# A change to a kernel

A Trainium2 kernel in raw Bass. Each change is traced through the code before it is run; then its result is given, and at the end why.

## The inputs

The reference program's inputs, by name, type and shape:

~~~text
L0_attn_hidden_states: float32 [8, 512, 128]
L0_attn_Wq: float32 [128, 256]
L0_attn_Wk: float32 [128, 256]
L0_attn_Wv: float32 [128, 128]
L0_attn_Wo: float32 [128, 128]
L0_ffn_Wg: float32 [128, 512]
L0_ffn_bg: float32 [512]
L0_ffn_Wu: float32 [128, 512]
L0_ffn_bu: float32 [512]
L0_ffn_Wd: float32 [512, 128]
L0_ffn_bd: float32 [128]
L0_ffn_Wq: float32 [128, 512]
L0_ffn_keys: float32 [4, 64, 2, 64]
L0_ffn_down_embed: float32 [512, 128]
L0_ffn_up_embed: float32 [512, 128]
L1_attn_norm1_w: float32 [128]
L1_attn_norm2_w: float32 [128]
L1_attn_in_proj_w: float32 [128, 512]
L1_attn_in_proj_b: float32 [512]
L1_attn_conv_w: float32 [256, 1, 3]
L1_attn_conv_b: float32 [256]
L1_attn_dt_w: float32 [256, 64]
L1_attn_dt_b: float32 [64]
L1_attn_bp_w: float32 [256, 64]
L1_attn_bp_b: float32 [64]
L1_attn_cp_w: float32 [256, 64]
L1_attn_cp_b: float32 [64]
L1_attn_s2i_w: float32 [64, 256]
L1_attn_s2i_b: float32 [256]
L1_attn_D_param: float32 [256]
L1_attn_out_w: float32 [256, 128]
L1_attn_out_b: float32 [128]
L1_attn_gate_w: float32 [128, 4]
L1_attn_gate_b: float32 [4]
L1_attn_e_w1: float32 [4, 128, 512]
L1_attn_e_b1: float32 [4, 512]
L1_attn_e_w2: float32 [4, 512, 128]
L1_attn_e_b2: float32 [4, 128]
L1_ffn_Wqkv: float32 [6, 128, 3072]
L1_ffn_q_scale: float32 [6, 64]
L1_ffn_k_scale: float32 [6, 64]
L1_ffn_Wo: float32 [6, 1024, 128]
L1_ffn_ln_g: float32 [6, 128]
L1_ffn_ln_b: float32 [6, 128]
L1_ffn_W1: float32 [6, 128, 682]
L1_ffn_b1: float32 [6, 682]
L1_ffn_W2: float32 [6, 341, 128]
L1_ffn_b2: float32 [6, 128]
~~~

## The kernel

This version passes the check below. Parts that the changes do not touch are left out, as marked.

~~~python
from contextlib import ExitStack
import numpy as np
import concourse.bass as bass
from concourse import mybir
from concourse.alu_op_type import AluOpType as ALU
ACT = mybir.ActivationFunctionType
F32 = mybir.dt.float32
F32R = mybir.dt.float32r
BF16 = mybir.dt.bfloat16
AX = mybir.AxisListType
P = 128
SEQS, SEQ = 8, 512
TILE = 128
# ... lines 14 to 17 left out
WIN = 32
# ... lines 19 to 30 left out
JOBS = 8
H_QK = 0
H_V = H_QK + JOBS * 2 * P
H_P = H_V + HEADS * DH
H_END = H_P + 4
PIECES = 4
# ... lines 37 to 45 left out
class Turn:
    def __init__(self, layer, seq, per_layer):
        self.layer, self.seq, self.per_layer = layer, seq, per_layer
        self.first = isinstance(layer, int) and layer == 0 and seq == 0
    def value(self, per, n):
        return self.layer * (self.per_layer * per) + (self.seq * per + n)
class Signal:
    def __init__(self, sem, per=0, primed=0):
        self.sem, self.per, self.primed, self.n = sem, per, primed, 0
    def prime(self):
        assert self.primed
        return self.sem, 1
    def up(self):
        self.n += 1
        return self.sem, 1
    def nth(self, n, turn=0):
        if isinstance(turn, Turn):
            value = turn.value(self.per, n + self.primed)
        else:
            value = turn * self.per + (n + self.primed) if self.per else n
        assert not isinstance(value, int) or value > 0
        return self.sem, value
    def last(self, turn=0):
# ... lines 69 to 71 left out
def network(nc, xf, wh_dram, wt_dram, tab_dram, const, depth, seqs):
    with ExitStack() as ctx:
        def sb(name, shape, dt=F32):
            return ctx.enter_context(nc.sbuf_tensor("c_" + name, shape, dt))
# ... lines 76 to 78 left out
        WH = sb("WH", [P, H_V], F32R)
        WL = sb("WL", [P, H_V], F32R)
# ... lines 81 to 85 left out
        xh = sb("xh", [P, 2, SEQ], F32R)
        xl = sb("xl", [P, 2, SEQ], F32R)
# ... lines 88 to 105 left out
        stage = sb("stage", [P, 2, SEQ])
        S = ctx.enter_context(nc.psum_tensor("c_S", [P, 2, 2, 512], F32))
# ... lines 108 to 113 left out
        wh_in = [sig(f"wh_in{i}") for i in range(2)]
# ... lines 115 to 120 left out
        layer_done = sig("layer_done", 2, 2)
        scales = sig("scales", 1)
        split = sig("split", 2 * PIECES)
        shifted = sig("shifted", 2)
        projected = sig("projected", 2 * JOBS)
        squared = sig("squared", 2 * JOBS)
        prods = sig("prods", 2 * JOBS)
        added = sig("added", JOBS)
        summed = sig("summed", JOBS)
        logs = sig("logs", JOBS)
        rinvs = sig("rinvs", JOBS)
        rotated = sig("rotated", JOBS)
        finished = sig("finished", JOBS)
        perm = [sig(f"perm{j}", 128) for j in range(JOBS)]
# ... lines 135 to 163 left out
        def job(n, now, nxt):
            return (n - 2) % NS, nxt if n >= 2 else now
        def job_before(n, now, nxt):
            return (n - 3) % NS, nxt if n >= 3 else now
        def job_finished(n, now, nxt):
            return (n - 4) % NS, nxt if n >= 4 else now
        def v_unit(n, now, nxt):
            return (n + 3) % NS, nxt if n >= 5 else now
# ... lines 172 to 177 left out
        def turns(eng, step):
            def one(now, nxt, prev, new=None, fresh=False):
                for n in range(NS):
                    step(n, now, nxt, prev, new, fresh)
            def at(l, s):
                return Turn(l, s, seqs)
            for n in range(2, NS):
                step(n, None, at(0, 0), None, None, False)
            one(at(0, 0), at(0, 1), None)
            with eng.Fori(0, depth - 1) as l:
                for s in range(1, seqs - 1):
                    one(at(l, s), at(l, s + 1), at(l, s - 1))
                one(at(l, seqs - 1), at(l + 1, 0), at(l, seqs - 2), new=l + 1)
                one(at(l + 1, 0), at(l + 1, 1), at(l, seqs - 1), fresh=True)
            l = depth - 1
            for s in range(1, seqs):
                one(at(l, s), at(l, s + 1) if s + 1 < seqs else None, at(l, s - 1))
            for n in range(NS):
                step(n, None, None, at(l, seqs - 1), None, False)
        with nc.Block() as block:
            @block.sync
            def _(sp):
                def heads_of(layer):
                    return wh_dram[bass.ds(layer, 1)].rearrange("a p c -> (a p) c") if not isinstance(layer, int) else wh_dram[layer]
                def permute(j, turn):
                    side, sub, kind = j // 4, j % 4 // 2, j % 2
                    sp.wait_ge(*finished.nth(j + 1, turn))
                    for c in range(2):
                        for r in range(2):
                            for half in range(2):
                                i, to = HALF * (2 * c + r), 64 * r + HALF * half
                                sp.dma_start(QK[to:to + HALF, side, kind, 2 * sub + c, :], F[i:i + HALF, kind, half, :]).then_inc(perm[j].sem, 16)
                def shift_values(side, part, turn):
                    v = 4 * side + 2 * part
                    sp.wait_ge(*v_put.nth(v + 2, turn))
                    lo, hi = (0, 3) if part == 0 else (3, 7)
                    for r in range(2):
                        a, b = slice(64 * r, 64 * r + WIN), slice(64 * r + WIN, 64 * r + KEYS)
                        sp.dma_start(VE[a, side, lo:hi, :], VO[b, side, lo:hi, :]).then_inc(ve_in[2 * side + part].sem, 16)
                        sp.dma_start(VE[b, side, lo:hi, :], VO[a, side, lo + 1:hi + 1, :]).then_inc(ve_in[2 * side + part].sem, 16)
                def load_piece(k, layer):
                    if k >= 2:
                        sp.wait_ge(*split.nth(2 * (k - 2) + 2, Turn(layer, 0, 1)))
                    sp.dma_start(stage[:, k % 2, :], heads_of(layer)[:, H_QK + 512 * k:H_QK + 512 * k + 512]).then_inc(wh_in[k % 2].sem, 16)
                def load_values(side, layer):
                    sp.dma_start(WV[:, side, :], heads_of(layer)[:, H_V + VS * side:H_V + VS * side + VS]).then_inc(wv_in[side].sem, 16)
                def load_scales(layer):
                    sp.dma_start(WN[:, :], heads_of(layer)[:, H_P:]).then_inc(wp_in.sem, 16)
                def load_tail(layer, lo, hi, done, *free):
                    w = wt_dram[bass.ds(layer, 1)].rearrange("a p c -> (a p) c") if not isinstance(layer, int) else wt_dram[layer]
                    for f in free:
                        sp.wait_ge(*f)
                    sp.dma_start(WT[:, lo:hi], w[:, lo:hi]).then_inc(done.sem, 16)
                def step(n, now, nxt, prev, new, fresh):
                    jf, tf = job_finished(n, now, nxt)
                    v, tv = v_unit(n, now, nxt)
                    if tf:
                        permute(jf, tf)
                    if v % 2 and tv:
                        shift_values(v // 4, v % 4 // 2, tv)
                    if new is not None:
                        if n == 0:
                            load_scales(new)
                            load_piece(0, new)
                            load_piece(1, new)
                        if n == 2:
                            sp.wait_ge(*v_done.nth(4, now))
                            load_values(0, new)
                            load_piece(2, new)
                        if n == 4:
                            load_piece(3, new)
                        if n == 5:
                            sp.wait_ge(*v_done.nth(8, now))
                            load_values(1, new)
                    if fresh:
                        if n == 3:
                            load_tail(now.layer, T_O, T_1, wo_in, wo_done.nth(PAIRS, prev))
                        if n == 7:
                            load_tail(now.layer, T_1, T_END, wf_in, layer_done.nth(2, prev))
                for k in range(2):
                    load_piece(k, 0)
                load_scales(0)
                sp.dma_start(base[:, :, :, :], tab_dram).then_inc(base_in.sem, 16)
                for side in range(SIDES):
                    load_values(side, 0)
                for k in range(2, PIECES):
                    load_piece(k, 0)
                load_tail(0, T_O, T_1, wo_in)
                load_tail(0, T_1, T_END, wf_in)
                turns(sp, step)
# ... lines 268 to 273 stand in the diff
                    nc.gpsimd.tensor_tensor(p, p, rs[:, n % 2, :].unsqueeze(2).broadcast_to([P, HS, KEYS]), ALU.mult).then_inc(*p_ready.up())
                def add_squares(j, turn):
                    pool.wait_ge(*squared.nth(2 * j + 2, turn))
                    nc.gpsimd.tensor_tensor(sq[:, 0], sq[:, 0], sq[:, 1], ALU.add).then_inc(*added.up())
                def rotate(j, turn):
                    pool.wait_ge(*prods.nth(2 * j + 2, turn))
                    if j >= 2:
                        pool.wait_ge(*perm[j - 2].nth(128, turn))
                    elif not turn.first:
                        pool.wait_ge(*perm[j - 2 + JOBS].nth(0, turn))
                    nc.gpsimd.tensor_tensor(F[:, j % 2], tAB[:, j % 2, 0], tAB[:, j % 2, 1], ALU.add).then_inc(*rotated.up())
                def step(n, now, nxt, prev, new, fresh):
                    j, tj = job(n, now, nxt)
# ... lines 287 to 296 stand in the diff
                def square(j, half, turn):
                    act.wait_ge(*prods.nth(2 * j + half + 1, turn))
                    if j or not turn.first:
                        act.wait_ge(*(added if half else summed).nth(j, turn))
                    nc.scalar.activation(sq[:, half], (PB if half else PA)[:, :], ACT.Square).then_inc(*squared.up())
                def inverse_norm(j, turn):
                    act.wait_ge(*summed.nth(j + 1, turn))
                    nc.scalar.activation(lnr[:, :], PD[:, :], ACT.Ln, bias=col["tiny"], scale=float(2 ** LN_SHIFT)).then_inc(*logs.up())
                    act.wait_ge(*logs.nth(j + 1, turn))
                    nc.scalar.activation(PD[:, :], lnr[:, :], ACT.Exp, bias=col["shift"], scale=-0.5).then_inc(*rinvs.up())
                def exp(n, turn):
                    act.wait_ge(*maxed.nth(n + 1, turn))
                    if n >= 2 or not turn.first:
                        act.wait_ge(*pt_done.nth(n - 1, turn))
                        act.wait_ge(*rs_ready.nth(n - 1, turn))
                    for i in range(HS):
                        c, r = i // 2, i % 2
                        e = nc.scalar.activation(Pb[:, n % 2, i, :], S[:, n % 2, r, c * KEYS:(c + 1) * KEYS], ACT.Exp,
                                                 bias=nb[:, n % 2, r * PS + c:r * PS + c + 1], scale=1.0, accum_out=sums[:, n % 2, i:i + 1])
                    e.then_inc(*exps.up())
                def out_copy(n, turn):
                    side, i = divmod(n, TILES)
                    act.wait_ge(*pv_done.nth(n + 1, turn))
                    if i == 0 and not turn.first:
                        act.wait_ge(*wo_done.nth(PS * side + PS - PAIRS, turn))
                    nc.scalar.activation(OT[:, PS * side:PS * side + PS, :, 2 * i:2 * i + 2, :].rearrange("p c e j q -> p e c (j q)"),
                                         S[:, n % 2, :, 0:PS * KEYS].rearrange("p e (c k) -> p e c k", c=PS), ACT.Copy).then_inc(*po_copied.up())
                def norm_squares(turn):
                    act.wait_ge(*cen_done.nth(1, turn))
                    nc.scalar.activation(csq[:, :], PC[:, :], ACT.Square).then_inc(*csq_ready.up())
                def norm_root(turn):
                    act.wait_ge(*var_done.nth(1, turn))
                    nc.scalar.activation(csq[:, :], S[:, 1, 1, :], ACT.Ln, bias=col["eps5"]).then_inc(*lnv.up())
                    act.wait_ge(*lnv.nth(1, turn))
                    nc.scalar.activation(rstd[:, :], csq[:, :], ACT.Exp, scale=-0.5).then_inc(*rstd_ready.up())
                def gate_copy(c, turn):
                    m = FCH[c][1]
                    act.wait_ge(*g_done.nth(c + 1, turn))
                    nc.scalar.activation(hh[0:m, c], PC[0:m, :], ACT.Copy).then_inc(*g_copied.up())
                def gates(turn):
                    act.wait_ge(*g_copied.nth(3, turn))
                    for c, (_, m) in enumerate(FCH):
                        nc.scalar.activation(hh[0:m, c], hh[0:m, c], ACT.Gelu, bias=par("b1", 3 + c)[0:m, :]).then_inc(*gelus.up())
                    nc.scalar.preload_act_table_set("natural_log_exp_and_others")
                def step(n, now, nxt, prev, new, fresh):
                    j, tj = job(n, now, nxt)
                    jb, tb = job_before(n, now, nxt)
                    m, tm = back(n, 1, now, prev)
                    if tb and not (prev and n == 6):
                        square(jb, 0, tb)
                        square(jb, 1, tb)
                    if now:
                        exp(n, now)
                    if prev and n == 5:
                        gate_copy(1, prev)
                    if tm:
                        out_copy(m, tm)
                    if tb:
                        inverse_norm(jb, tb)
                    if prev and n == 2:
                        norm_squares(prev)
                    if prev and n == 3:
                        norm_root(prev)
                    if prev and n == 4:
                        gate_copy(0, prev)
                    if prev and n == 5:
                        gate_copy(2, prev)
                        if tj:
                            square(j, 0, tj)
                            square(j, 1, tj)
                        gates(prev)
                nc.scalar.preload_act_table_set("natural_log_exp_and_others")
                act.wait_ge(*zeroed.nth(1))
                turns(act, step)
            @block.tensor
            def _(pe):
                def proj(j, half, turn, bank):
                    c = H_QK + j * 2 * P + half * P
                    w, x = slice(c, c + P), turn.seq % 2
                    nc.tensor.matmul(bank[:, :], WH[:, w], xh[:, x], start=True, stop=False)
                    nc.tensor.matmul(bank[:, :], WL[:, w], xh[:, x], start=False, stop=False)
                    nc.tensor.matmul(bank[:, :], WH[:, w], xl[:, x], start=False, stop=True).then_inc(*projected.up())
                def first(j, turn):
                    if j == 0:
                        pe.wait_ge(*shifted.nth(2, turn))
                    if turn.seq == 0 and j % 2 == 0:
                        pe.wait_ge(*split.nth(j + 2, Turn(turn.layer, 0, 1)))
                    if j or not turn.first:
# ... lines 385 to 392 left out
                def sumsq(j, turn):
                    pe.wait_ge(*added.nth(j + 1, turn))
                    if j or not turn.first:
                        pe.wait_ge(*finished.nth(j, turn))
                    nc.tensor.matmul(PD[:, :], ones_head, sq[:, 0], start=True, stop=True).then_inc(*summed.up())
                def v_proj(v, turn, j, tj):
                    side, i = divmod(v, TILES)
                    if tj:
                        pe.wait_ge(*squared.nth(2 * j, tj))
                    elif v == 5:
                        pe.wait_ge(*squared.nth(2 * JOBS, turn))
                    if turn.seq == 0 and i == 0:
                        pe.wait_ge(wv_in[side].sem, turn.layer * 16 + 16)
                    at = turn.seq * (SEQ + 1) + i * TILE
                    for a in range(2):
                        for r in range(2):
                            mm = nc.tensor.matmul(PB[64 * r:64 * r + 64, a * VR:(a + 1) * VR], xf[:, at + KEYS * a:at + KEYS * a + KEYS],
                                                  WV[:, side, r * VR:(r + 1) * VR], start=True, stop=True)
                    mm.then_inc(*v_done.up())
                def scores(n, turn):
                    side, i = divmod(n, TILES)
                    if n >= 2 or not turn.first:
# ... lines 415 to 434 left out
                def values(n, turn):
# ... lines 436 to 439 left out
                    pe.nop(nofuse=True)
# ... lines 441 to 448 left out
                def out_proj(p, turn):
                    if p == 0:
                        pe.wait_ge(wo_in.sem, turn.layer * 16 + 16)
                        pe.wait_ge(*layer_done.nth(0, turn))
                    pe.wait_ge(*po_copied.nth(TILES * (p // PS + 1), turn))
                    for e in range(2):
                        w = (T_X if e else T_O) + p * P
                        mm = nc.tensor.matmul(PC[:, 256 * e:256 * e + 256], WT[:, w:w + P], OT[:, p, e].rearrange("p j q -> p (j q)"),
                                              start=p == 0 and e == 0, stop=p == PAIRS - 1, skip_group_check=True)
                    mm.then_inc(*wo_done.up())
                def centre(turn):
                    pe.wait_ge(*x1_ready.nth(2, turn))
                    nc.tensor.matmul(PC[:, :], const.cen, x1s[:, 0:SEQ], start=True, stop=True).then_inc(*cen_done.up())
                def variance(turn, now):
                    if now:
                        pe.wait_ge(*exps.nth(4, now))
                    pe.wait_ge(*csq_ready.nth(1, turn))
                    nc.tensor.matmul(S[:, 1, 1, :], ones_mean, csq[:, :], start=True, stop=True).then_inc(*var_done.up())
                def gate(c, turn):
                    f, m = FCH[c]
                    if c == 0:
                        pe.wait_ge(wf_in.sem, turn.layer * 16 + 16)
                        pe.wait_ge(*xn_ready.nth(1, turn))
                    else:
                        pe.wait_ge(*g_copied.nth(c, turn))
                    nc.tensor.matmul(PC[0:m, :], WT[:, T_1 + FF + f:T_1 + FF + f + m], xn[:, :], start=True, stop=True).then_inc(*g_done.up())
                def value(c, turn):
                    f, m = FCH[c]
                    if c == 0:
                        pe.wait_ge(*g_copied.nth(3, turn))
                    else:
                        pe.wait_ge(*h_ready.nth(c, turn))
                    nc.tensor.matmul(PC[0:m, :], WT[:, T_1 + f:T_1 + f + m], xn[:, :], start=True, stop=True).then_inc(*u_done.up())
                def outer(turn):
                    pe.wait_ge(*h_ready.nth(3, turn))
                    for c, (_, m) in enumerate(FCH):
                        mm = nc.tensor.matmul(PC[:, :], WT[0:m, T_2 + c * P:T_2 + (c + 1) * P], hh[0:m, c], start=c == 0, stop=c == 2,
                                              skip_group_check=True)
                    mm.then_inc(*w2_done.up())
                def step(n, now, nxt, prev, new, fresh):
                    j, tj = job(n, now, nxt)
                    jb, tb = job_before(n, now, nxt)
                    v, tv = v_unit(n, now, nxt)
                    m, tm = back(n, 1, now, prev)
                    if now:
                        scores(n, now)
                    if tm:
                        if prev and n == 4:
                            pe.wait_ge(*lnv.nth(1, prev))
                        values(m, tm)
                    if tv:
                        v_proj(v, tv, j, tj)
                    if prev:
                        if n < 2:
                            out_proj(4 * n, prev)
                            out_proj(4 * n + 1, prev)
                        if n == 5:
                            gate(1, prev)
                        if n == 6:
                            value(0, prev)
                        if n == 7:
                            value(2, prev)
                    if tj:
                        first(j, tj)
                    if tb:
                        sumsq(jb, tb)
                    if tj:
                        second(j, tj, v, tv)
                    if prev:
                        if n < 2:
                            out_proj(4 * n + 2, prev)
                            out_proj(4 * n + 3, prev)
                        if n == 2:
                            centre(prev)
                        if n == 3:
                            variance(prev, now)
                        if n == 4:
                            gate(0, prev)
                        if n == 5:
                            gate(2, prev)
                        if n == 7:
                            outer(prev)
                    if now:
                        turn_probs(n, now)
                    if prev and n == 6:
                        value(1, prev)
# ... lines 535 to 547 stand in the diff
                    if j == 0 and not half and turn.seq == 0:
                        dve.wait_ge(*scales.nth(1, Turn(turn.layer, 0, 1)))
                    dve.wait_ge(*projected.nth(2 * j + half + 1, turn))
                    if j >= 2:
                        dve.wait_ge(*rotated.nth(j - 1, turn))
                    elif not turn.first:
                        dve.wait_ge(*rotated.nth(j - 1, turn))
                    nc.vector.scalar_tensor_tensor(out=tAB[:, kind, half], in0=bank[:, :].unsqueeze(1).broadcast_to([P, 2, SEQ]),
                                                   scalar=WP[:, 2 * kind + half:2 * kind + half + 1], in1=table, op0=ALU.mult, op1=ALU.mult)\
                        .then_inc(*prods.up())
                def finish(j, turn):
                    dve.wait_ge(*rotated.nth(j + 1, turn))
                    dve.wait_ge(*rinvs.nth(j + 1, turn))
                    nc.vector.scalar_tensor_tensor(out=F[:, j % 2], in0=PD[:, :].unsqueeze(1).broadcast_to([P, 2, SEQ]), scalar=1.0 / NORM_MIN,
                                                   in1=F[:, j % 2], op0=ALU.min, op1=ALU.mult).then_inc(*finished.up())
                def v_copy(v, turn):
                    side, i = divmod(v, TILES)
                    dve.wait_ge(*v_done.nth(v + 1, turn))
                    if i == 0 and not turn.first:
                        dve.wait_ge(*pv_done.nth(TILES * side + TILES - NS, turn))
                    nc.vector.tensor_copy(VO[:, side, 2 * i:2 * i + 2, :].rearrange("p j c -> p (j c)"), PB[:, :]).then_inc(*v_put.up())
                def row_max(n, turn):
                    dve.wait_ge(*s_done.nth(n + 1, turn))
                    nc.vector.tensor_reduce(nb[:, n % 2].rearrange("p (r c) -> p r c", r=2),
                                            S[:, n % 2, :, 0:PS * KEYS].rearrange("p r (c k) -> p r c k", c=PS),
                                            AX.X, ALU.max, negate=True).then_inc(*maxed.up())
                def inv_sum(n, turn):
                    dve.wait_ge(*exps.nth(n + 1, turn))
                    if n >= 2 or not turn.first:
                        dve.wait_ge(*p_ready.nth(n - 1, turn))
                    nc.vector.reciprocal(rs[:, n % 2], sums[:, n % 2]).then_inc(*rs_ready.up())
                def pt_copy(n, turn):
                    dve.wait_ge(*pt_done.nth(n + 1, turn))
                    if n or not turn.first:
                        dve.wait_ge(*pv_done.nth(n, turn))
                    nc.vector.tensor_copy(PTs[:, :, :].rearrange("p c q -> p (c q)"), S[:, n % 2, 0, :]).then_inc(*pt_copied.up())
                HALVES = ((slice(0, 64), 0), (slice(64, P), 1))
                def in_order(a):
                    return a.rearrange("p (e j q) -> p j e q", e=2, q=WIN)
                def residual(turn):
                    dve.wait_ge(*wo_done.nth(PAIRS, turn))
                    at = turn.seq * (SEQ + 1)
                    for rows, skew in HALVES:
                        nc.vector.tensor_tensor(x1s[rows, skew:skew + SEQ].rearrange("p (j e q) -> p j e q", e=2, q=WIN), in_order(PC[rows, :]),
                                                xf[rows, at + skew:at + skew + SEQ].rearrange("p (j e q) -> p j e q", e=2, q=WIN), ALU.add)\
                            .then_inc(*x1_ready.up())
                def scale(turn):
                    dve.wait_ge(*rstd_ready.nth(1, turn))
                    nc.vector.scalar_tensor_tensor(out=xn[:, :], in0=PC[:, :], scalar=par("g"), in1=rstd[:, :],
                                                   op0=ALU.mult, op1=ALU.mult).then_inc(*xnorm.up())
                    dve.wait_ge(*xnorm.nth(1, turn))
                    nc.vector.tensor_scalar(xn[:, :], xn[:, :], par("b"), None, ALU.add).then_inc(*xn_ready.up())
                def hidden(c, turn):
                    m = FCH[c][1]
                    dve.wait_ge(*u_done.nth(c + 1, turn))
                    dve.wait_ge(*gelus.nth(c + 1, turn))
                    nc.vector.scalar_tensor_tensor(out=hh[0:m, c], in0=PC[0:m, :], scalar=par("b1", c)[0:m, :],
                                                   in1=hh[0:m, c], op0=ALU.add, op1=ALU.mult).then_inc(*h_ready.up())
                def finish_turn(turn):
                    dve.wait_ge(*w2_done.nth(1, turn))
                    at = turn.seq * (SEQ + 1)
# ... lines 609 to 630 stand in the diff
                        finish(jf, tf)
                    if prev and n == 2:
                        residual(prev)
                    if prev and n == 4:
                        scale(prev)
                    if prev and n == 7:
# ... lines 637 to 646 stand in the diff
                        hidden(2, prev)
                    if tj:
                        products(j, 1, tj)
                    if now:
# ... lines 651 to 668 stand in the diff
A_Q = 0
A_K = A_Q + HEADS * 64
A_V = A_K + HEADS * 64
A_O = A_V + P
A_G = A_O + 4 * P
A_U = A_G + 512
A_D = A_U + 512
A_DOWN = A_D + 512
A_UP = A_DOWN + 512
A_WQT = A_UP + 512
A_KEYS = A_WQT + 512
A_BG = A_KEYS + 256
A_BU = A_BG + 4
A_BD = A_BU + 4
A_SEL = A_BD + 1
A_SPR = A_SEL + P
A_EPS = A_SPR + 4 * P
A_LOWQ = A_EPS + 4
A_LOWK = A_LOWQ + 1
A_END = A_LOWK + 1
BIG = 1e30
TOP = 8
ROUTED = (1, 6, 11)
SPAN = {0: 0, 1: 512, 3: 896, 2: 1024}
SPANS = 1280
def level0(nc, x, w_dram, const, seqs):
    with ExitStack() as ctx:
        def sb(name, shape, dt=F32):
            return ctx.enter_context(nc.sbuf_tensor("a_" + name, shape, dt))
        def sig(name, per=0, primed=0):
            return Signal(ctx.enter_context(nc.semaphore("a_" + name)), per, primed)
        ident, ones_mean, ones_head, col = const.ident, const.mean, const.head, const.col
        W = sb("W", [P, A_END])
        Wsim = sb("Wsim", [P, 512])
        cen = sb("cen", [P, SEQ])
        csq = sb("csq", [P, SEQ])
        rstd = sb("rstd", [P, SEQ])
        xn = sb("xn", [P, SEQ])
        QS = sb("QS", [P, HEADS // 2, SEQ], F32R)
        KS = sb("KS", [P, HEADS // 2, SEQ], F32R)
        high = sb("high", [P, 2, SEQ], F32R)
        V = sb("V", [P, TILES, HEADS, 32])
        AT = sb("AT", [P, 2, SPANS])
        sim = sb("sim", [P, TILES, 8, 64])
        sg = sb("sg", [P, TILES, 512])
        m8 = sb("m8", [P, 8, TOP])
        cand = sb("cand", [P, 4, TOP, TOP])
        c8 = sb("c8", [P, 4, TOP])
        nmax = sb("nmax", [P, 4])
        dlt = sb("dlt", [P, 4, TOP])
        ex8 = sb("ex8", [P, 4, TOP])
        Z = sb("Z", [P, 4])
        rZ = sb("rZ", [P, 4])
        penx = sb("penx", [P, 4, TOP])
        peny = sb("peny", [P, 4, 64])
        xm = sb("xm", [P, 4, TOP])
        ym = sb("ym", [P, 4, 64])
        D = sb("D", [P, 4, TOP, 64])
        E = sb("E", [P, 4, 512])
        pacc = sb("pacc", [P, 512])
        tot = sb("tot", [P, 1])
        rest = sb("rest", [P, 1])
        M = sb("M", [P, TILES, 512])
        MT = sb("MT", [P, 4, SEQ])
        rden = sb("rden", [P, SEQ])
        U = sb("U", [P, 4, SEQ])
        gs = sb("gs", [P, 4, SEQ])
        hT = gs
        sgate = csq
        B = ctx.enter_context(nc.psum_tensor("a_B", [P, 8, 512], F32))
        PD = 31 * TILES
        w_in = sig("w_in")
        ones_set = sig("ones_set")
        gathered = sig("gathered", 1)
        folded = sig("folded")
        wsim_ready = sig("wsim_ready")
        out_done = sig("out_done", 1, 1)
        mean_done = sig("mean_done", 1)
        centred = sig("centred", 1)
        squared = sig("squared", 1)
# ... lines 749 to 785 left out
        with nc.Block() as block:
            @block.sync
            def _(sp):
                sp.dma_start(W[:, :], w_dram).then_inc(w_in.sem, 16)
            @block.gpsimd
            def _(pool):
# ... lines 792 to 796 left out
                with pool.Fori(0, seqs) as turn:
# ... lines 798 to 806 left out
            def _(act):
# ... lines 808 to 827 left out
                def body(turn, following):
# ... lines 829 to 865 left out
                    if following is not None:
# ... lines 867 to 871 left out
                    if following is not None:
# ... lines 873 to 882 left out
                with act.Fori(0, seqs - 1) as turn:
                    body(turn, turn + 1)
                body(seqs - 1, None)
            @block.tensor
            def _(pe):
                pe.wait_ge(w_in.sem, 16)
# ... lines 889 to 900 left out
                def body(turn, following):
# ... lines 902 to 960 left out
                    def up(c):
                        if c >= 2:
                            pe.wait_ge(*h_ready.nth(c - 1, turn))
                        nc.tensor.matmul(B[:, 4 + c % 2, :], W[:, A_U + c * P:A_U + (c + 1) * P], xn[:, :], start=True, stop=True).then_inc(*up_done.up())
# ... lines 965 to 978 left out
                    if following is not None:
# ... lines 980 to 984 left out
                    if following is not None:
# ... lines 986 to 1004 left out
                with pe.Fori(0, seqs - 1) as turn:
                    body(turn, turn + 1)
                body(seqs - 1, None)
            @block.vector
            def _(dve):
                def centre(turn):
                    dve.wait_ge(*mean_done.nth(1, turn))
                    nc.vector.tensor_tensor(cen[:, :], x[:, bass.ds(turn * SEQ, SEQ)], B[:, 0, :], ALU.subtract).then_inc(*centred.up())
# ... lines 1013 to 1066 left out
                def body(turn, following):
# ... lines 1068 to 1089 left out
                    def divide(g):
                        dve.wait_ge(*den_done.nth(g + 1, turn))
                        nc.vector.tensor_tensor(U[:, g, :], U[:, g, :], B[:, 7 - g % 2, :], ALU.mult).then_inc(*o_ready.up())
# ... lines 1093 to 1101 left out
                    divide(0)
                    divide(1)
                    gate(2)
                    gate(3)
                    if following is not None:
                        centre(following)
                    divide(2)
                    divide(3)
                    if following is not None:
# ... lines 1111 to 1122 left out
                with dve.Fori(0, seqs - 1) as turn:
                    body(turn, turn + 1)
                body(seqs - 1, None)
# ... lines 1126 to 1142 left out
def level1(nc, x, xf, s1, w_dram, const, seqs):
    with ExitStack() as ctx:
        def sb(name, shape, dt=F32):
            return ctx.enter_context(nc.sbuf_tensor("b_" + name, shape, dt))
# ... lines 1147 to 1157 left out
        S = [STATES, SEQ]
# ... lines 1159 to 1211 left out
        with nc.Block() as block:
            @block.sync
            def _(sp):
                sp.dma_start(W[:, :], w_dram).then_inc(w_in.sem, 16)
            @block.gpsimd
            def _(pool):
# ... lines 1218 to 1220 left out
                nc.gpsimd.memset(xf[:, :].rearrange("p (s t) -> p s t", s=seqs)[:, :, 0:1], 0.0).then_inc(*zeroed.up())
                pool.wait_ge(*xf_ready.nth(0))
                pool.wait_ge(*zeroed.nth(2))
                with pool.Fori(0, seqs) as turn:
                    xf_ready.n = 0
                    pool.wait_ge(*xn_ready.nth(1, turn))
                    nc.gpsimd.tensor_copy(xf[0:64, bass.ds(turn * (SEQ + 1), SEQ)], xn[0:64, :]).then_inc(*xf_ready.up())
                    nc.gpsimd.tensor_copy(xf[64:P, bass.ds(turn * (SEQ + 1) + 1, SEQ)], xn[64:P, :]).then_inc(*xf_ready.up())
                    xf_ready.full()
            @block.scalar
            def _(act):
                nc.scalar.preload_act_table_set("natural_log_exp_and_others")
                act.wait_ge(w_in.sem, 16)
                with act.Fori(0, seqs) as turn:
# ... lines 1235 to 1237 left out
                    def inverse_root(out, ln_out, src, eps, n):
                        act.wait_ge(*sums.nth(n, turn))
                        nc.scalar.activation(ln_out, src, ACT.Ln, bias=eps).then_inc(*lnd.up())
# ... lines 1241 to 1275 left out
            def _(pe):
                pe.wait_ge(w_in.sem, 16)
                with pe.Fori(0, seqs) as turn:
# ... lines 1279 to 1341 left out
            def _(dve):
                nc.vector.memset(rz[:, :], 0.0).then_inc(*out_done.prime())
                dve.wait_ge(w_in.sem, 16)
                dve.wait_ge(*zeroed.nth(2))
                TT, STT, TSC = nc.vector.tensor_tensor, nc.vector.scalar_tensor_tensor, nc.vector.tensor_scalar
                with dve.Fori(0, seqs) as turn:
# ... lines 1348 to 1352 left out
                    TT(cen[:, :], x[:, bass.ds(turn * SEQ, SEQ)], B[:, 0, :], ALU.subtract).then_inc(*cen_ready.up())
# ... lines 1354 to 1381 left out
                    TT(yc[:, :], y[:, :], B[0:STATES, 3, :], ALU.subtract).then_inc(*cen_ready.up())
# ... lines 1383 to 1411 left out
                    TT(ls[:, :].rearrange("p (t e) -> p t e", t=TILES), lt, mxl[:, :].unsqueeze(2).broadcast_to([P, TILES, EXPERTS]), ALU.subtract).then_inc(*ls_ready.up())
# ... lines 1413 to 1445 left out
COLS = {"tiny": 2.0 ** -64, "shift": LN_SHIFT / 2 * float(np.log(2.0)), "eps5": 1e-5, "eps6": 1e-6}
# ... lines 1447 to 1467 left out
def result(nc, x_kept, s1_kept, xf, out_dram, seqs):
    with ExitStack() as ctx:
        def sb(name):
            return ctx.enter_context(nc.sbuf_tensor("d_" + name, [P, seqs * SEQ], F32))
# ... lines 1472 to 1474 left out
        loads = [ctx.enter_context(nc.semaphore(f"d_load{i}")) for i in range(seqs)]
        gates, prod, total, stored = sig("silu"), sig("product"), sig("total"), sig("stored")
        part = [slice(i * SEQ, (i + 1) * SEQ) for i in range(seqs)]
        with nc.Block() as block:
            @block.scalar
            def _(act):
                for i in range(seqs):
                    at = i * (SEQ + 1)
                    nc.scalar.activation(g[0:64, part[i]], xf[0:64, at:at + SEQ], ACT.Silu).then_inc(*gates.up())
                    nc.scalar.activation(g[64:P, part[i]], xf[64:P, at + 1:at + 1 + SEQ], ACT.Silu).then_inc(*gates.up())
            @block.vector
            def _(dve):
                for i in range(seqs):
# ... lines 1488 to 1493 left out
            def _(sp):
                for i in range(seqs):
                    sp.dma_start(s1[:, part[i]], s1_kept[:, part[i]]).then_inc(loads[i], 16)
                    sp.dma_start(x[:, part[i]], x_kept[:, part[i]]).then_inc(loads[i], 16)
                for i in range(seqs):
                    sp.wait_ge(*total.nth(i + 1))
                    sp.dma_start(out_dram[:, part[i]], g[:, part[i]]).then_inc(stored.sem, 16)
                sp.wait_ge(stored.sem, 16 * seqs)
def program(nc, x_dram, wa, wb, wh, wt, tab, c32_dram, out_dram):
    with ExitStack() as ctx:
        def sb(name, shape, dt=F32, at=ctx):
            return at.enter_context(nc.sbuf_tensor(name, shape, dt))
        xf = sb("xf", [P, SEQS * (SEQ + 1)])
# ... lines 1507 to 1512 left out
        with ExitStack() as early:
            x = sb("x", [P, SEQS * SEQ], at=early)
# ... lines 1515 to 1526 left out
            s1 = sb("s1", [P, SEQS * SEQ], at=early)
            level1(nc, x, xf, s1, wb, const, SEQS)
            keep(nc, [(x_kept, x[:, :]), (s1_kept, s1[:, :])])
        network(nc, xf, wh, wt, tab, const, DEPTH, SEQS)
        result(nc, x_kept, s1_kept, xf, out_dram, SEQS)
# ... lines 1532 to 1573 left out
    before = np.tril(np.ones((EXPERTS, EXPERTS)), -1).reshape(1, -1)
# ... lines 1575 to 1588 left out
def pack_network(d):
# ... lines 1590 to 1595 left out
    qk = qkv[:, :, 0:2 * n].reshape(DEPTH, P, 2, JOBS // 2, 4, 2, HALF)
    H[:, :, H_QK:H_QK + 2 * n] = qk.transpose(0, 1, 3, 2, 5, 4, 6).reshape(DEPTH, P, 2 * n)
# ... lines 1598 to 1601 left out
    for at, order in ((T_O, wo), (T_X, wo[:, :, ::-1])):
        T[:, :, at:at + n] = order.reshape(DEPTH, PAIRS, P, P).transpose(0, 2, 1, 3).reshape(DEPTH, P, n)
# ... lines 1604 to 1625 left out
def constants():
# ... lines 1627 to 1636 left out
    first = np.where(p < WIN, k <= i, inner)
    for n, ok in enumerate((first, inner)):
# ... lines 1639 to 1668 left out
~~~

## The check

Each version is built for the chip and then run in the instruction-level simulator with its race detector on. The run must end, and the outputs must be finite and agree with the reference within bounds. A version can fail by a data race, a semaphore race, a deadlock, NaN or inf, wrong values, a read of memory that it has not written, or a refusal by the build. The simulator fills memory that was never written with NaN and refuses most reads of bytes that still belong to an earlier tile.

## Change 1, to the kernel above

~~~diff
--- before.py
+++ after.py
@@ -268,6 +268,22 @@
             @block.gpsimd
             def _(pool):
                 nc.gpsimd.memset(x1s[:, 0:1], 0.0).then_inc(*zeroed.up())
+                def shift(turn, now):
+                    if now and not now.first:
+                        pool.wait_ge(*layer_done.nth(-2, now))
+                    src, x = xf[:, turn.seq * (SEQ + 1):turn.seq * (SEQ + 1) + SEQ], turn.seq % 2
+                    pool.nop(nofuse=True)
+                    nc.gpsimd.tensor_copy(xh[:, x], src).then_inc(*shifted.up())
+                    pool.wait_ge(*shifted.nth(1, turn))
+                    nc.gpsimd.tensor_tensor(xl[:, x], src, xh[:, x].bitcast(F32), ALU.subtract).then_inc(*shifted.up())
+                def divide(k, layer):
+                    pool.wait_ge(wh_in[k % 2].sem, layer * 32 + 16 * (k // 2 + 1))
+                    c, w = H_QK + 512 * k, stage[:, k % 2]
+                    hi, lo = WH[:, c:c + 512], WL[:, c:c + 512]
+                    pool.nop(nofuse=True)
+                    nc.gpsimd.tensor_copy(hi, w).then_inc(*split.up())
+                    pool.wait_ge(*split.nth(2 * k + 1, Turn(layer, 0, 1)))
+                    nc.gpsimd.tensor_tensor(lo, w, hi.bitcast(F32), ALU.subtract).then_inc(*split.up())
                 def normalise(n, turn):
                     pool.wait_ge(*rs_ready.nth(n + 1, turn))
                     p = Pb[:, n % 2]
@@ -287,10 +303,19 @@
                     jb, tb = job_before(n, now, nxt)
                     if tb:
                         add_squares(jb, tb)
+                    if nxt and now and n == 0:
+                        shift(nxt, now)
+                    if new is not None:
+                        for at, k in ((1, 0), (2, 1), (4, 2), (6, 3)):
+                            if n == at:
+                                divide(k, new)
                     if now:
                         normalise(n, now)
                     if tj:
                         rotate(j, tj)
+                shift(Turn(0, 0, seqs), None)
+                for k in range(PIECES):
+                    divide(k, 0)
                 turns(pool, step)
             @block.scalar
             def _(act):
@@ -535,13 +560,6 @@
                 turns(pe, step)
             @block.vector
             def _(dve):
-                def shift(turn, now):
-                    if now and not now.first:
-                        dve.wait_ge(*layer_done.nth(-2, now))
-                    src, x = xf[:, turn.seq * (SEQ + 1):turn.seq * (SEQ + 1) + SEQ], turn.seq % 2
-                    nc.vector.tensor_copy(xh[:, x], src).then_inc(*shifted.up())
-                    dve.wait_ge(*shifted.nth(1, turn))
-                    nc.vector.tensor_tensor(xl[:, x], src, xh[:, x].bitcast(F32), ALU.subtract).then_inc(*shifted.up())
                 def products(j, half, turn):
                     kind = j % 2
                     bank, table = (PB, base[:, kind, 0:2]) if half else (PA, base[:, kind, 1:3])
@@ -609,22 +627,17 @@
                     for rows, skew in HALVES:
                         nc.vector.scalar_tensor_tensor(out=xf[rows, at + skew:at + skew + SEQ], in0=PC[rows, :], scalar=par("b2")[rows, :],
                                                        in1=x1s[rows, skew:skew + SEQ], op0=ALU.add, op1=ALU.add).then_inc(*layer_done.up())
-                def take_scales(layer):
+                def take_scales(layer, now=None):
+                    if now:
+                        dve.wait_ge(*prods.nth(2 * JOBS, now))
                     dve.wait_ge(wp_in.sem, layer * 16 + 16)
                     nc.vector.tensor_copy(WP[:, :], WN[:, :]).then_inc(*scales.up())
-                def divide(k, layer):
-                    dve.wait_ge(wh_in[k % 2].sem, layer * 32 + 16 * (k // 2 + 1))
-                    c, w = H_QK + 512 * k, stage[:, k % 2]
-                    hi, lo = WH[:, c:c + 512], WL[:, c:c + 512]
-                    nc.vector.tensor_copy(hi, w).then_inc(*split.up())
-                    dve.wait_ge(*split.nth(2 * k + 1, Turn(layer, 0, 1)))
-                    nc.vector.tensor_tensor(lo, w, hi.bitcast(F32), ALU.subtract).then_inc(*split.up())
                 def step(n, now, nxt, prev, new, fresh):
                     j, tj = job(n, now, nxt)
                     jf, tf = job_finished(n, now, nxt)
                     v, tv = v_unit(n, now, nxt)
                     if new is not None and n == 2:
-                        take_scales(new)
+                        take_scales(new, now)
                     if now:
                         row_max(n, now)
                     if tf:
@@ -637,10 +650,10 @@
                         hidden(1, prev)
                     if tv:
                         v_copy(v, tv)
+                    if tj:
+                        products(j, 0, tj)
                     if now:
                         inv_sum(n, now)
-                    if tj:
-                        products(j, 0, tj)
                     if prev and n == 6:
                         hidden(0, prev)
                     if prev and n == 7:
@@ -651,18 +664,9 @@
                         pt_copy(n, now)
                     if prev and n == 7:
                         finish_turn(prev)
-                    if nxt and now and n == 0:
-                        shift(nxt, now)
-                    if new is not None:
-                        for at, k in ((1, 0), (2, 1), (4, 2), (6, 3)):
-                            if n == at:
-                                divide(k, new)
                 for i in range(2):
                     nc.vector.memset(nb[:, i, :], 0.0).then_inc(*layer_done.prime())
                 dve.wait_ge(*zeroed.nth(1))
-                shift(Turn(0, 0, seqs), None)
-                for k in range(PIECES):
-                    divide(k, 0)
                 dve.wait_ge(base_in.sem, 16)
                 take_scales(0)
                 turns(dve, step)
~~~

### Trace

1. Hunks in the diff's order.
   - Pool gains `shift` (reads `xf`; writes `xh`, `xl`; ups `shifted`; waits `layer_done`) and `divide` (reads `stage`; writes `WH`, `WL`; ups `split`; waits `wh_in`), each with a `pool.nop(nofuse=True)`.
   - Pool's `step` calls `shift` at n=0 and `divide` at n=1, 2, 4, 6, between `add_squares` and `normalise`. Its prologue does the first shift and four divides.
   - DVE loses `shift` and `divide`.
   - `take_scales` gains a wait on `prods`.
   - DVE's `products(j, 0)` moves ahead of `inv_sum`.
   - DVE loses the `step` and prologue calls.

2. Operand legality. All operands of the moved instructions (`xf`, `xh`, `xl`, `stage`, `WH`, `WL`) come from `nc.sbuf_tensor`, so the Trainium skill's rule that GpSimd cannot access PSUM is met. Shapes are [P, 512] on both sides: `512 * k` to `512 * k + 512` for k=0..3 covers columns 0..2047, and `H_V` is 8·2·128 = 2048. The outputs keep the F32R type that the DVE wrote, and the bitcast reads are F32 as before. No buffer is added.

3. Back-to-back Pool instructions. The Trainium skill warns that consecutive Pool instructions are no barrier between Q7 cores. Here the subtraction reads what the copy wrote, and `pool.wait_ge(*shifted.nth(1, turn))` and `pool.wait_ge(*split.nth(2 * k + 1, ...))` stand between them. For turn 0 the first value is 1, met by the copy's increment; for k=3, layer 0, it is 7. Each semaphore now has Pool as its only incrementer, so no foreign increment can meet the wait.

4. Does `shift` overwrite `xh` while TensorE still reads it? With turn index t, `layer_done.nth(-2, now)` is 2t, since per=2 and primed=2. For t=1 the value is 2, which the priming memsets alone satisfy, so it orders nothing about turn 0. At t=1 `shift` writes slot 0 for turn 2; the readers are turn 0's projections, the last being job 7. Job 7 of turn 0 falls in step n=1 of turn 0, where Pool runs `rotate(7, turn 0)` with `pool.wait_ge(*prods.nth(16, turn))`. The DVE raises prods 16 only after waiting `projected.nth(16)`, reached by the last matmul on `xl`. Pool's own earlier wait therefore covers it, and the same chain holds for a middle t and in the loop.

5. Does `shift` read a stale `xf`? The columns for turn t+1 were last written by `finish_turn` of turn t-7. A value of 2t means turns 0..t-2 are finished, which includes t-7. In the first layer the data come from the earlier level's separate block. A later `finish_turn` of the same sequence follows the projections, which wait `shifted.nth(2)`, raised by the last read. The WAR side closes as well.

6. `WH`/`WL` overwritten too early? `new` is set in turn (l, 7). There jobs 6 and 7 project at steps 0 and 1; jobs 0..5 did so in steps 2..7 of turn 6. Piece k holds jobs 2k and 2k+1. Pool's `divide(0)` at step 1 follows its `rotate(0)` and `rotate(1)` for turn 7, each waiting both halves' prods. `divide(3)` at step 6 follows `rotate(6)` at step 0 and `rotate(7)` at step 1. All projected readers are behind.

7. `stage` reload. `load_piece(0, new)` and `load_piece(1, new)` have no `split` wait; earlier the DVE's order of `divide` before `finish` protected them. Does anything now? The last readers are `divide(2)` and `divide(3)` of the previous layer, ending at split 6 and 8. TensorE's `first` waits `split.nth(j + 2, ...)` at seq 0: 6 for j=4 and 8 for j=6. Then projected, prods, rotated and `finished` follow, and SP has waited `finished` for those jobs in `permute` long before turn 7. Ordered transitively. Pieces 2 and 3 wait split 2 and 4, raised after the subtraction.

8. Consumers of the pieces. `first(0)` of the new layer is at step 2 and needs split 2, from Pool step 1. `first(2)` at step 4 needs 4, from Pool step 2; `first(4)` at step 6 needs 6, from step 4; `first(6)` at the following step 0 needs 8, from step 6. Each supply is earlier in Pool's queue.

9. Can Pool block itself through SP? `divide(0)` at step 1 needs SP's step 0 load, behind `finished.nth(5)` and `v_put.nth(4)`, both from DVE step 0, which draw on Pool only through step 0. `divide(2)` at step 4 needs SP step 2: `finished` for job 6, `v_put.nth(6)`, `v_done.nth(4)` and split 2, all independent of Pool step 4. `divide(3)` at step 6 needs SP step 4: `finished` 1 of the next turn (rotated 1 from Pool step 2, `rinvs` 1 from ScalarE step 3), `v_put.nth(8)` and split 4. None reaches Pool step 6. In the prologue SP's pieces 2 and 3 wait split 2 and 4, which Pool reaches from pieces 0 and 1. `shift` at step 0 waits for DVE step 7 of turn t-1, which needs only earlier Pool steps.

10. `products(j, 0)` before `inv_sum(n)`. Does the projection depend on `inv_sum(n)`? In step n TensorE reaches `first(j)` after `scores(n)`, `values(n-1)` and `v_proj`. `values(n-1)` follows DVE step n-1's `pt_copy`; `v_proj` needs squares of job j-1, which ScalarE issues before `exp(n)` (at n=6 they were done in step 5). `exp(n)` waits `rs_ready.nth(n - 1)`, tile n-2. At n=5 ScalarE's `square(3, ...)` awaits this step's products, and what precedes it needs only `first`, `sumsq` and gates. At n=7 `value(2)` needs `hidden(1)`, still ahead of the moved line. `rotated.nth(j - 1)` is job j-2, from Pool step n-2. `normalise(n)` needs `inv_sum(n)`, which no longer precedes the product but does not feed it. Lines 385 to 392 and 415 to 434 are left out; nothing printed closes a cycle.

11. `take_scales(new, now)` waits prods 16 of `now`, whose last increment is DVE step 1; the call is at step 2. It can be met, and it orders the `WP` overwrite behind its readers. `take_scales(0)` passes no `now`. The first new product waits `scales.nth(1)`.

12. Weighing. The riskiest new access is the unguarded `stage` reload against Pool's reads; `split.nth(j + 2, ...)` in `first`, through `finished` in `permute`, closes it. The `xh` overwrite at t=1 closes by `rotate`'s prods wait. No fault remains in the printed lines; the residual risk is in the hidden waits and F32R outputs on Pool. The forecast is a pass.

Verdict before the run: it passes the check (chance of passing: 84 in 100).

### Result

The version passed the check. It also gave the right result on a Trainium2 chip.

## Why change 1 passed

A near version failed with a data race:

~~~text
RaceCondition: Single-core race (core 0)
WRITE(c_WP) without proper synchronization with prior op READ(c_WP) which is DVE instruction #2365, but this WRITE is only synchronized with DVE instructions through #2364.
[cut]
~~~

From that version to this one:

~~~diff
--- before.py
+++ after.py
@@ -628,5 +628,7 @@
                         nc.vector.scalar_tensor_tensor(out=xf[rows, at + skew:at + skew + SEQ], in0=PC[rows, :], scalar=par("b2")[rows, :],
                                                        in1=x1s[rows, skew:skew + SEQ], op0=ALU.add, op1=ALU.add).then_inc(*layer_done.up())
-                def take_scales(layer):
+                def take_scales(layer, now=None):
+                    if now:
+                        dve.wait_ge(*prods.nth(2 * JOBS, now))
                     dve.wait_ge(wp_in.sem, layer * 16 + 16)
                     nc.vector.tensor_copy(WP[:, :], WN[:, :]).then_inc(*scales.up())
@@ -636,5 +638,5 @@
                     v, tv = v_unit(n, now, nxt)
                     if new is not None and n == 2:
-                        take_scales(new)
+                        take_scales(new, now)
                     if now:
                         row_max(n, now)
~~~

The weak place is `WP`. `take_scales(new, now)` overwrites it on DVE at step 2 of a layer's last turn, while `products` reads it as `scalar=WP[:, ...]`. The last reader is `products(7, 1)`, issued in step 1.

In the kernel before the change, `divide(0, new)` on DVE at the end of step 1 waited for `split.nth(2 * k + 1, ...)`, raised by its own copy after those products. That likely ordered the later overwrite. The change moves `divide` to Pool, and this DVE wait goes with it.

The near version lacks `dve.wait_ge(*prods.nth(2 * JOBS, now))`. Its message says that the write to `c_WP` is synchronized only through #2364, while the read is #2365. Likely #2365 is `products(7, 1)` and #2364 is `inv_sum(1)`, issued just before it. `pt_copy(1)` waits on `pt_done`, and that chain likely runs back, through `turn_probs`, whose lines are left out, to `normalise` and `rs_ready`.

With 2·8 = 16, the added wait is met only by the second half of job 7, so every read of the old scales has finished.

The deciding rule comes from the message: DVE issue order does not order a write after an earlier read. The Trainium skill states the like for a DVE read after write without a semaphore.

The trace in hindsight. Step 11 decided it: prods 16, "whose last increment is DVE step 1", orders the overwrite. It did not name the lost `split` wait that made the new line necessary.

Step 10 is false at "what precedes it needs only `first`, `sumsq` and gates". Before that `square(3, ...)`, ScalarE also issues `exp(5)`, which waits `maxed.nth(6)`, `pt_done.nth(4)` and `rs_ready.nth(4)`, and an `out_copy`, which waits `pv_done`. None of these needs step 5's products, so the conclusion stands.

Step 10 also rested on left-out TensorE lines. The result settles that doubt, and the one in step 12 about hidden waits and F32R outputs on Pool.

To carry over. When work moves off DVE, list the self-waits that leave with it, and check whether a later DVE overwrite, here of `WP`, relied on one to follow its earlier readers.
